# A change to a kernel

A Trainium2 kernel in raw Bass. Each change is traced through the code before it is run; then its result is given, and at the end why.

## The inputs

From the reference program:

~~~python
kernel_name = 'mk_seq_postln_d2_jaxref_r8_e1a34d'
~~~

The reference program's inputs, by name, type and shape:

~~~text
L0_attn_x: float32 [2, 512, 256]
L0_attn_Wq: float32 [256, 256]
L0_attn_Wk: float32 [256, 256]
L0_attn_Wv: float32 [256, 256]
L0_attn_Wo: float32 [256, 256]
L0_ffn_SU_ug: float32 [256]
L0_ffn_SU_dp: float32 [1024]
L0_ffn_Wscale_ug: float32 [2048]
L0_ffn_Wscale_dp: float32 [256]
L0_ffn_W_up: float32 [1024, 256]
L0_ffn_W_gate: float32 [1024, 256]
L0_ffn_W_down: float32 [256, 1024]
L1_attn_w_qkv: float32 [3072, 256]
L1_attn_w_out: float32 [256, 2048]
L1_attn_q_norm_w: float32 [64]
L1_attn_k_norm_w: float32 [64]
L1_ffn_w_gate: float32 [1024, 256]
L1_ffn_w_up: float32 [1024, 256]
L1_ffn_w_down: float32 [256, 1024]
~~~

## The kernel

This version passes the check below. Parts that the changes do not touch are left out, as marked.

~~~python
from contextlib import ExitStack
import numpy as np
import concourse.bass as bass
from concourse import mybir
ALU = mybir.AluOpType
ACT = mybir.ActivationFunctionType
AX = mybir.AxisListType
F32 = mybir.dt.float32
F32R = mybir.dt.float32r
BF16 = mybir.dt.bfloat16
P = 128
B, T, C = 2, 512, 256
KB = C // P
TT = T // P
LN_EPS = 1e-5
# ... lines 16 to 22 left out
PART_AT = [(W0_AT[kbs[0]], sum(T - kb * P for kb in kbs)) for kbs in PART_BLOCKS]
INTER = 1024
NI = INTER // P
# ... lines 26 to 29 left out
GV = GW + HD1
GN = GW + HD1
# ... lines 32 to 49 left out
RING = 6
# ... lines 51 to 154 left out
TENSOR_DRAIN = [("out1", 7, 0), ("proj1", 12, 1), ("turn1q", 9, 0), ("turn1k", 9), ("turn_p", 8, 1), ("proj1", 12, 0),
# ... lines 156 to 159 left out
    ("turn_p", 9, 3), ("out1", 8, 1), ("proj1", 14, 1), ("xt", 3, 0), ("turn1q", 11, 1), ("turn1q", 11, 0),
# ... lines 161 to 173 left out
    ("pv1", 15, 0), ("pv1", 15, 1), ("up", 1, 1), ("out1", 15, 0), ("out1", 15, 1), ("up", 1, 2), ("down", 1, 0),
    ("up", 1, 3), ("up", 1, 4), ("down", 1, 1), ("up", 1, 5), ("up", 1, 6), ("down", 1, 2), ("down", 1, 3),
    ("down", 1, 4), ("xt", 3, 1), ("up", 1, 7), ("down", 1, 5)]
SCALAR_DRAIN = [("proj1", 12, 1), ("turn1q", 9, 1), ("turn1q", 9, 0), ("turn1k", 9), ("squares", 11),
# ... lines 178 to 182 left out
    ("turn1q", 11, 0), ("proj1", 14, 1), ("xt", 3, 0), ("turn1q", 11, 1), ("turn1k", 11), ("pv1", 9, 1),
# ... lines 184 to 188 left out
    ("turn_p", 11, 3), ("chunk", ("ug1", 0)), ("exps", 12, 2), ("exps", 12, 3), ("pv1", 11, 1), ("squares", 15),
    ("turn1q", 13, 1), ("turn1q", 13, 0), ("turn_p", 12, 1), ("wout", 12), ("turn_p", 12, 2), ("turn1k", 13),
    ("turn_p", 12, 0), ("exps", 13, 0), ("turn_p", 12, 3), ("exps", 13, 1), ("pv1", 12, 0), ("exps", 13, 2),
    ("exps", 13, 3), ("chunk", ("ug1", 1)), ("turn1q", 14, 1), ("pv1", 12, 1), ("turn1k", 14), ("turn_p", 13, 1),
    ("turn1q", 14, 0), ("turn_p", 13, 0), ("wout", 13), ("exps", 14, 0), ("pv1", 13, 0), ("exps", 14, 1),
    ("turn_p", 13, 2), ("turn_p", 13, 3), ("exps", 14, 2), ("turn1q", 15, 0), ("pv1", 13, 1), ("exps", 14, 3),
    ("chunk", ("down1", 0)), ("turn1k", 15), ("turn1q", 15, 1), ("turn_p", 14, 0), ("turn_p", 14, 2),
    ("turn_p", 14, 1), ("wout", 14), ("exps", 15, 0), ("exps", 15, 1), ("turn_p", 14, 3), ("exps", 15, 2),
    ("pv1", 14, 1), ("exps", 15, 3), ("pv1", 14, 0), ("up", 1, 0), ("turn_p", 15, 0), ("chunk", ("ug1", 2)),
    ("turn_p", 15, 1), ("turn_p", 15, 3), ("wout", 15), ("turn_p", 15, 2), ("pv1", 15, 1), ("pv1", 15, 0),
    ("up", 1, 1), ("chunk", ("ug1", 3)), ("up", 1, 2), ("up", 1, 3), ("up", 1, 4), ("chunk", ("down1", 1)),
    ("up", 1, 5), ("xt", 3, 1), ("up", 1, 6), ("up", 1, 7)]
VECTOR_DRAIN = [("values1", 11), ("rope_sums", 10), ("probs", 8, 3), ("maxima", 9, 0), ("maxima", 9, 1),
    ("square_sums", 11), ("normed", 10), ("pv1", 8, 0), ("maxima", 9, 3), ("maxima", 9, 2), ("probs", 9, 0),
    ("probs", 9, 1), ("ln_add", 2, 0, 0), ("pv1", 8, 1), ("ln_stats", 2, 0, 0), ("ln_add", 2, 0, 1), ("cosines", 11),
    ("probs", 9, 2), ("ln_stats", 2, 0, 1), ("probs", 9, 3), ("values1", 12), ("ln_norm", 2, 0, 0),
    ("ln_norm", 2, 0, 1), ("rope_sums", 11), ("maxima", 10, 0), ("maxima", 10, 1), ("square_sums", 12),
    ("normed", 11), ("maxima", 10, 2), ("probs", 10, 1), ("maxima", 10, 3), ("pv1", 9, 0), ("cosines", 12),
    ("probs", 10, 0), ("probs", 10, 2), ("xt", 3, 0), ("probs", 10, 3), ("values1", 13), ("pv1", 9, 1),
# ... lines 208 to 218 left out
    ("up", 1, 0), ("pv1", 15, 1), ("pv1", 15, 0), ("up", 1, 1), ("ln_add", 2, 1, 0), ("ln_stats", 2, 1, 0),
    ("ln_add", 2, 1, 1), ("ln_stats", 2, 1, 1), ("ln_norm", 2, 1, 0), ("up", 1, 2), ("up", 1, 3), ("up", 1, 4),
    ("ln_norm", 2, 1, 1), ("up", 1, 5), ("xt", 3, 1), ("up", 1, 6), ("up", 1, 7)]
GPSIMD_DRAIN = [("sines", 11), ("wout", 8), ("rms_inverses", 11), ("ln", 2, 0), ("sines", 12), ("wout", 9),
    ("rms_inverses", 12), ("sines", 13), ("wout", 10), ("rms_inverses", 13), ("sines", 14), ("wout", 11),
    ("rms_inverses", 14), ("sines", 15), ("chunk", ("ug1", 0)), ("wout", 12), ("rms_inverses", 15),
    ("chunk", ("ug1", 1)), ("wout", 13), ("chunk", ("down1", 0)), ("wout", 14), ("chunk", ("ug1", 2)), ("wout", 15),
    ("ln", 2, 1), ("chunk", ("ug1", 3)), ("chunk", ("down1", 1))]
def between_steps():
    s = []
    for n in range(4, 10):
        s += [("up", 0, n), ("down", 0, n - 2)]
        if n == 4:
            s += [("chunk", ("msk", 0)), ("chunk", ("eye", 0)), ("rope_tables",)]
        s.append(("chunk", ("qkv", n - 4)))
    s.append(("ln", 1, 0))
    return s
def steady_steps():
    s = []
    for k in range(STEADY[0], STEADY[1]):
        s.append(("attn1", k))
# ... lines 240 to 257 stand in the diff
    with ExitStack() as ctx:
        def sem(name):
            return ctx.enter_context(nc.semaphore(name))
        def place(scope, name, shape, dt=F32):
            return scope.enter_context(nc.sbuf_tensor(name, [P] + shape, dt))
        def keep(name, shape, dt=F32):
            return place(ctx, name, shape, dt)
        xh = keep("x_t_high", [B, KB, T], F32R)
        xl = keep("x_t_low", [B, KB, T], F32R)
        xn = keep("x_rows", [B * TT, C])
        raw = keep("raw_chunks", [SLOTS, 1024])
# ... lines 269 to 273 left out
        sign_dp = keep("sign_dp", [NI])
        scale_ug = keep("scale_ug", [2 * NI])
        scale_dp = keep("scale_dp", [C])
        bias0 = keep("bias_threshold", [1])
        parity = keep("head_parity", [2])
        half = keep("minus_half", [REP * (REP + 1)])
        stats = keep("ln_stats", [TT, 6])
        mv = keep("ln_mean_var", [TT, 2])
        var_eps = keep("ln_var_eps", [TT])
        rstd = keep("ln_rstd", [TT])
        rs0 = keep("row_sums0", [TT, HG])
        ri0 = keep("row_inverse0", [TT, HG])
        with ExitStack() as s:
            ug0, dn0 = [], []
            for c in range(2):
                ug0.append(place(s, f"ug0_high_low{c}", [2, 2, 1024], F32R))
                dn0.append(place(s, f"down0_high_low{c}", [2, 1024], F32R))
            end_a = nc.sbuf_base
        with ExitStack() as s:
            place(s, "below_tree", [4096], F32)
            tree = place(s, "down_tree", [2, NI, C], F32)
        with ExitStack() as s:
# ... lines 296 to 299 left out
            wol = place(s, "wout_low", [2, 2, C], F32R)
# ... lines 301 to 303 left out
        with ExitStack() as s:
            wt = place(s, "weights_t", [2, HG, W0_COLS], F32)
            dtmp = place(s, "down_scaled", [2, 512], F32)
            pair = place(s, "ug0_sum_difference", [1024], F32)
# ... lines 308 to 316 left out
        with ExitStack() as s:
# ... lines 318 to 324 left out
            an = place(s, "out0_rows", [TT, C], F32)
# ... lines 326 to 329 left out
        with ExitStack() as s:
# ... lines 331 to 342 left out
            woh = place(s, "wout_high", [2, 2, C], F32R)
# ... lines 344 to 354 left out
        for layer, at in ((0, ffn0_at), (1, ffn1_at)):
            with ExitStack() as s:
                place(s, f"below_ffn{layer}", [(at - base_c) // 4])
                ffn_buffers.append((place(s, f"silu_gate{layer}", [2, T], F32), place(s, f"hidden{layer}", [2, T], F32),
                                    place(s, f"hidden_high{layer}", [HIDDEN_SLOTS[layer], T], F32R),
                                    place(s, f"hidden_low{layer}", [HIDDEN_SLOTS[layer], T], F32R)))
        ps = ctx.enter_context(nc.psum_tensor("psum", [P, 8, 512], F32))
        full = [sem(f"bank{i}_full") for i in range(8)]
        emptied_ = [sem(f"bank{i}_emptied") for i in range(8)]
        ch_in = [sem(f"chunk_in{i}") for i in range(SLOTS)]
        ch_hi = sem("chunk_high")
        first_in = {name: sem(f"first_half_in_{name}") for name, _ in HALVED}
        first_hi, first_lo = sem("first_halves_high"), sem("first_halves_low")
        ch_lo = {"dve": sem("chunk_low_dve"), "pool": sem("chunk_low_pool")}
        const_in = {name: sem("in_" + name) for name in
                    ("identity", "parity", "sign_ug", "sign_dp", "scale_ug", "scale_dp")}
        scales_set = sem("scales_set")
        pair_done = sem("ug0_pair_done")
        rows_in = [sem(f"x_rows_in{b}") for b in range(B)]
        tree_in = sem("tree_in")
        tables_in = sem("tables_in")
        stored = sem("rows_stored")
        bias_set = sem("bias_set")
        warm_set = sem("warm_operand_set")
        vaug_zero = sem("v0_zeroed")
        vaug_set = sem("v0_ones_set")
        half_set = sem("minus_half_set")
        vlink = sem("dve_own_order")
        plink = sem("pool_own_order")
        ln_var = sem("ln_var_ready")
        ln_rstd = sem("ln_rstd_ready")
        xn_done = sem("x_rows_ready")
        hi_done = sem("high_of_bank")
        w_mask = sem("weights0_masked")
        tree_done = sem("tree_done")
        dn_hi = sem("down0_high_done")
        dn_lo = sem("down0_low_done")
        hh_done, hl_done = sem("hidden_high_done"), sem("hidden_low_done")
        tabs_done = sem("rope_tables_done")
        sq_done, ss_done, rr_done = sem("squares_done"), sem("square_sums_done"), sem("rms_inverse_done")
        sin_done, cos_done, rope_sum = sem("sin_part_done"), sem("cos_part_done"), sem("rope_sum_done")
        qn_done = sem("roped_done")
        v1_done = sem("v1_done")
        mx_done = [sem(f"minus_max_done{c}") for c in range(TT)]
        pr_done = [sem(f"probs_done{c}") for c in range(TT)]
        job = {}
# ... lines 401 to 408 left out
        def emptied(eng, *keys):
            for key in keys:
                bank, n = job[key]
                eng.wait_ge(emptied_[bank], n + 1)
# ... lines 413 to 421 left out
        def _(pe):
            def claim(key, bank=None):
                if bank is None:
                    bank = ring_at[0] % RING
                    ring_at[0] += 1
                job[key] = (bank, fills[bank])
                if fills[bank]:
                    pe.wait_ge(emptied_[bank], fills[bank])
                fills[bank] += 1
                for out in unmarked:
                    after_out[out] = key
                unmarked.clear()
                return ps[:, bank, :], full[bank]
# ... lines 435 to 439 left out
            acc = {}
            begun = set()
            def first(step, k):
                new = (step, k) not in begun
                begun.add((step, k))
                return new
            def x_ready(layer, b):
                if layer == 0:
                    chunk_wait(pe, ("x", b))
                else:
                    emptied(pe, *[("xt", layer, b, kb) for kb in range(KB)])
            def warm(count):
                bank = ring_at[0] % RING
                if fills[bank]:
                    pe.wait_ge(emptied_[bank], fills[bank])
                pe.wait_ge(warm_set, 1)
                for _ in range(count):
                    nc.tensor.matmul(ps[:, bank, 0:256], wt[:, 0, 0, 0:P], wt[:, 0, 0, 0:256], start=True, stop=True)
            def qk0(b, m):
# ... lines 459 to 467 left out
                for z, kb in by_block if (b, m) == (0, 0) else by_operand:
# ... lines 469 to 474 left out
                    at = z * C + m * P
                    mm = three(o, (w0h[:, 0, kb, at:at + P], w0l[:, 0, kb, at:at + P]),
                               (xh[:, b, kb, :], xl[:, b, kb, :]), kb == 0, kb == KB - 1)
                    if kb == KB - 1:
                        mm.then_inc(done, 1)
            def v0(b):
                chunk_wait(pe, ("w0", 1))
                for half_ in range(2):
                    o, done = claim(("v0", b, half_))
                    for t2 in range(2):
                        t = 2 * half_ + t2
                        for kb in range(KB):
                            mm = three(o[:, t2 * C:(t2 + 1) * C],
                                       (xh[:, b, kb, t * P:(t + 1) * P], xl[:, b, kb, t * P:(t + 1) * P]),
                                       (w0h[:, 1, kb, 0:C], w0l[:, 1, kb, 0:C]), kb == 0, kb == KB - 1)
                    mm.then_inc(done, 1)
            def scores0(b, hg, part):
# ... lines 492 to 495 left out
                at = 0
                for kb in PART_BLOCKS[part]:
                    w = T - kb * P
                    keys = slice(kb * P, (kb + 1) * P)
                    for h4 in range(HG):
                        r = slice(32 * h4, 32 * h4 + 32)
                        mm = nc.tensor.matmul(heads[h4][0][:, at:at + w], k0[r, m, odd, keys], q0[r, m, kb * P:T],
                                              start=True, stop=True)
                        if kb == PART_BLOCKS[part][-1]:
                            mm.then_inc(heads[h4][1], 1)
                    at += w
            def pv0(b, hg, half_):
                n = b * NHG + hg
                if half_ == 0:
                    acc["pv0"] = claim(("pv0", b, hg), 6)
                    emptied(pe, ("v0", b, 0), ("v0", b, 1))
                    pe.wait_ge(vaug_set, 1)
                o, done = acc["pv0"]
                for kb in (2 * half_, 2 * half_ + 1):
                    pe.wait_ge(w_mask, TT * n + kb + 1)
                    for h4 in range(HG):
                        w = T - kb * P
                        mm = nc.tensor.matmul(o[32 * h4:32 * h4 + 32, kb * P:T], vaug[:, kb, 8 * (hg // 2) + 2 * h4 + hg % 2, :],
                                              wt[:, hg % 2, h4, W0_AT[kb]:W0_AT[kb] + w],
                                              start=kb == 0, stop=kb == TT - 1, skip_group_check=True)
                if half_:
                    mm.then_inc(done, 1)
            def turn0(b, hg):
                emptied(pe, ("pv0", b, hg))
                pe.wait_ge(const_in["identity"], 16)
                o, done = claim(("turn0", b, hg), 7)
                for t in range(TT):
                    mm = nc.tensor.transpose(o[:, t * P:(t + 1) * P], osb[:, t * P:(t + 1) * P], ident[:])
                mm.then_inc(done, 1)
            def at0(b):
                emptied(pe, *[("turn0", b, hg) for hg in range(NHG)])
                for kb in range(KB):
                    o, done = claim(("at0", b, kb))
                    for t in range(TT):
                        mm = nc.tensor.transpose(o[:, t * P:(t + 1) * P], an[:, t, kb * P:(kb + 1) * P], ident[:])
                    mm.then_inc(done, 1)
            def wo0(b):
                emptied(pe, *[("at0", b, kb) for kb in range(KB)])
                for half_ in range(2):
                    o, done = claim(("y", 0, b, half_))
                    for t2 in range(2):
                        t = 2 * half_ + t2
                        for kb in range(KB):
                            mm = three(o[:, t2 * C:(t2 + 1) * C],
                                       (ath[:, kb, t * P:(t + 1) * P], atl[:, kb, t * P:(t + 1) * P]),
                                       (w0h[:, 1, kb, C:2 * C], w0l[:, 1, kb, C:2 * C]), kb == 0, kb == KB - 1)
                    mm.then_inc(done, 1)
            def xt(layer, b):
                pe.wait_ge(xn_done, (layer - 1) * B + b + 1)
                for kb in range(KB):
                    o, done = claim(("xt", layer, b, kb))
                    for t in range(TT):
                        mm = nc.tensor.transpose(o[:, t * P:(t + 1) * P], xn[:, b * TT + t, kb * P:(kb + 1) * P],
                                                 ident[:])
                    mm.then_inc(done, 1)
            def prep_ug(c):
                chunk_wait(pe, ("ug0", c))
                for m in range(KB):
                    o, done = claim(("prep_ug", c, m))
                    nc.tensor.matmul(o, had[:], ph[:, m * 512:(m + 1) * 512], start=True, stop=False)
                    nc.tensor.matmul(o, had[:], pl[:, m * 512:(m + 1) * 512], start=False, stop=True).then_inc(done, 1)
            def prep_down(c):
                chunk_wait(pe, ("had", 0))
                chunk_wait(pe, ("down0", c))
                for m in range(2):
                    o, done = claim(("prep_down", c, m))
# ... lines 567 to 569 left out
            def up(layer, n):
                b, i = divmod(n, NI)
                if i == 0:
                    x_ready(1 + 2 * layer, b)
                if layer == 0:
                    emptied(pe, *[("prep_ug", i // 2, m) for m in range(KB)])
                else:
                    chunk_wait(pe, ("ug1", i // 2))
                wh, wl = [up_weights(layer, i // 2, z) for z in range(2)]
                for u in (1, 0):
                    o, done = claim(("ffn", layer, n, u))
                    for kb in range(KB):
                        at = kb * 512 + (i % 2) * 256 + u * P
# ... lines 583 to 589 stand in the diff
                    for half_ in range(2):
                        acc[half_] = claim(("y", 1 + 2 * layer, b, half_), 6 + half_)
                if layer == 0:
                    pe.wait_ge(dn_lo, i // 2 + 1)
                else:
                    chunk_wait(pe, ("down1", i // 4))
# ... lines 596 to 608 stand in the diff
                if first("proj1", k):
                    if g == 0:
                        x_ready(2, b)
                    chunk_wait(pe, ("qkv", g))
                o, done = claim(("proj1", k, t))
                for kb in range(KB):
                    mm = three(o[:, 0:GV], (xh[:, b, kb, t * P:(t + 1) * P], xl[:, b, kb, t * P:(t + 1) * P]),
                               (qkv[:, g, 0, kb * GV:(kb + 1) * GV], qkv[:, g, 1, kb * GV:(kb + 1) * GV]),
                               kb == 0, kb == KB - 1)
                mm.then_inc(done, 1)
            def turn1k(k):
                pe.wait_ge(qn_done, k + 1)
                o, done = claim(("turn1k", k))
                for t in range(TT):
                    mm = nc.tensor.transpose(o[:, t * P:(t + 1) * P], qn[:, t, REP * HD1:GN], ident[:])
                mm.then_inc(done, 1)
            def turn1q(k, hp):
                pe.wait_ge(qn_done, k + 1)
                o, done = claim(("turn1q", k, hp))
                for t in range(TT):
                    mm = nc.tensor.transpose(o[:, t * P:(t + 1) * P], qn[:, t, hp * P:(hp + 1) * P], ident[:])
                mm.then_inc(done, 1)
            def scores1(k, half_):
                chunk_wait(pe, ("eye", 0))
                banks = [claim(("scores1", k, 2 * half_ + h2)) for h2 in range(2)]
                rows = [slice(HD1 * h2, HD1 * (h2 + 1)) for h2 in range(2)]
                for h2 in range(2):
                    nc.tensor.matmul(banks[h2][0], eye2[rows[h2], :], wmask[rows[h2], half_, :], start=True, stop=False,
                                     skip_group_check=True)
                emptied(pe, ("turn1k", k), ("turn1q", k, 0), ("turn1q", k, 1))
                n = k % 2
                for q4 in range(4):
                    qb = 4 * half_ + q4
                    k0, k1 = max(0, (qb - 1) * WIN), (qb + 1) * WIN
                    at = q4 * P + P - (k1 - k0)
                    for h2 in range(2):
                        o, done = banks[h2]
                        mm = nc.tensor.matmul(o[:, at:at + k1 - k0],
                                              qt1[rows[h2], n, qb, :, :].rearrange("p a w -> p (a w)"),
                                              kt1[rows[h2], n, k0:k1], start=False, stop=True, skip_group_check=True)
                        if q4 == 3:
                            mm.then_inc(done, 1)
            def turn_p(k, c):
                pe.wait_ge(pr_done[c], k + 1)
                o, done = claim(("turn1p", k, c))
                for q in range(4):
                    mm = nc.tensor.transpose(o[:, q * P:(q + 1) * P], pr[:, c, q, :], ident[:])
                mm.then_inc(done, 1)
            def pv1(k, half_):
                if first("pv1", k):
                    pe.wait_ge(v1_done, k + 1)
                o, done = claim(("pv1", k, half_))
                emptied(pe, ("turn1p", k, 2 * half_), ("turn1p", k, 2 * half_ + 1))
                for q4 in range(4):
                    for h2 in range(2):
                        cols = slice(q4 * P, (q4 + 1) * P)
                        mm = nc.tensor.matmul(o[64 * h2:64 * h2 + 64, cols],
                                              v1[:, k % 5, 1 - q4 % 2, 2 * half_ + q4 // 2, :],
                                              prt[:, 2 * half_ + h2, cols], start=True, stop=True)
                mm.then_inc(done, 1)
            acc1 = {}
            def out1(k, half_):
                b, g = divmod(k, KV)
                if g == 0:
                    acc1[half_] = claim(("y", 2, b, half_), 6 + half_)
                if first("out1", k):
                    chunk_wait(pe, ("wout", k))
                emptied(pe, ("pv1", k, half_))
                o, done = acc1[half_]
                for t2 in range(2):
                    t = 2 * half_ + t2
                    for hp in range(2):
                        mm = three(o[:, t2 * C:(t2 + 1) * C],
                                   (ah[:, hp, t * P:(t + 1) * P], al[:, hp, t * P:(t + 1) * P]),
                                   (woh[:, k % 2, hp, :], wol[:, k % 2, hp, :]),
                                   g == 0 and hp == 0 and t2 == 0, g == KV - 1 and hp == 1,
                                   skip_group_check=True)
                if g == KV - 1:
                    mm.then_inc(done, 1)
                unmarked.append((k, half_))
            in_pass = dict(proj1=proj1, turn1k=turn1k, turn1q=turn1q, scores1=scores1, turn_p=turn_p, pv1=pv1, out1=out1)
# ... lines 690 to 693 left out
            do = dict(warm=warm, qk0=qk0, v0=v0, scores0=scores0, pv0=pv0, turn0=turn0, at0=at0, wo0=wo0, xt=xt,
                      prep_ug=prep_ug, prep_down=prep_down, up=up, down=down, attn1=attn1, **in_pass)
            for step, *args in (TENSOR_FIRST + BETWEEN + TENSOR_FILL + STEADY_STEPS
                                 + TENSOR_DRAIN + LAST):
                if step in do:
                    do[step](*args)
        def take(eng, key):
            bank, n = job[key]
            eng.wait_ge(full[bank], n + 1)
            return ps[:, bank, :], emptied_[bank]
        def filled(eng, key):
            bank, n = job[key]
            eng.wait_ge(full[bank], n + 1)
# ... lines 707 to 725 left out
        def _(sp):
            def load_half(n, kb):
# ... lines 728 to 730 left out
                sp.dma_start(raw[:, n % SLOTS, cols], dram[name][:, 0, cols]).then_inc(signal, 16)
            def load_chunk(n):
                k = LOADS[n]
                name, c = CHUNKS[k][:2]
                if n >= SLOTS:
                    chunk_wait(sp, CHUNKS[LOADS[n - SLOTS]][:2])
                sp.dma_start(raw[:, n % SLOTS, 0:CHUNK_COLS[name]],
                             dram[name][:, c % KV if name == "wout" else c, :]).then_inc(ch_in[n % SLOTS], 16)
            def load_const(tile, name):
                sp.dma_start(tile[:], dram[name]).then_inc(const_in[name], 16)
# ... lines 741 to 746 left out
            sp.dma_start(tree[:, 0].rearrange("p a b -> p (a b)"),
                         dram["down0"].rearrange("p c n -> p (c n)")).then_inc(tree_in, 16)
            load_chunk(SLOTS)
            for tile, name in ((ident, "identity"), (scale_dp, "scale_dp"), (sign_dp, "sign_dp"),
                               (scale_ug, "scale_ug"), (sign_ug, "sign_ug")):
                load_const(tile, name)
            load_chunk(SLOTS + 1)
            for b in range(B):
                rows = slice(b * TT, (b + 1) * TT)
                sp.dma_start(xn[:, rows, :], dram["x_rows"][:, rows, :]).then_inc(rows_in[b], 16)
            for n in range(SLOTS + 2, len(LOADS)):
                if CHUNKS[LOADS[n]][0] == "msk":
                    filled(sp, ("y", 0, B - 1, 1))
# ... lines 760 to 769 stand in the diff
                o, _ = take(act, key)
                hi_no[key] = len(hi_no) + 1
                if scale:
                    nc.scalar.activation(dst, o, ACT.Copy, **scale).then_inc(hi_done, 1)
                else:
                    nc.scalar.copy(dst, o).then_inc(hi_done, 1)
            def half_chunk(key):
                act.wait_ge(first_in[key[0]], 16)
                n = HALVED.index(key)
                nc.scalar.copy(chunk_target(*key)[0][:, 0:512], raw[:, n, 0:512]).then_inc(first_hi, 1)
            def chunk(key):
# ... lines 781 to 790 left out
                elif kind == "pair":
                    act.wait_ge(pair_done, c + 1)
                    src = pair[:]
                else:
                    act.wait_ge(tree_done, 1)
                    src = tree[:, 1, 4 * c:4 * c + 4, :].rearrange("p a b -> p (a b)")
# ... lines 797 to 799 left out
            def qk0(b, m):
# ... lines 801 to 803 left out
                o, _ = take(act, ("qk0", b, 1, m))
                hi_no["qk0", b, 1, m] = len(hi_no) + 1
                nc.scalar.activation(k0[:, m, 0, :], o, ACT.Copy, scale=parity[:, 0:1]).then_inc(hi_done, 1)
                o, done = take(act, ("qk0", b, 0, m))
                nc.scalar.activation(q0[:, m, :], o, ACT.Copy, scale=float(HD0) ** -0.5).then_inc(done, 1)
            def v0(b):
                act.wait_ge(vaug_zero, 1)
                for half_ in range(2):
                    o, done = take(act, ("v0", b, half_))
                    nc.scalar.copy(vaug[:, 2 * half_:2 * half_ + 2, :, 0:HD0],
                                   o.rearrange("p (t h d) -> p t h d", t=2, h=H0)).then_inc(done, 1)
            def scores0(b, hg, part):
                act.wait_ge(bias_set, 1)
                at, w = PART_AT[part]
                for h4 in (0, 2):
                    o, done = take(act, ("scores0", b, hg, part, h4))
                    nc.scalar.activation(wt[:, hg % 2, h4, at:at + w], o[:, 0:w], ACT.Relu,
                                         bias=bias0[:]).then_inc(done, 1)
            def pv0(b, hg, half_):
                if half_ == 0:
                    return
                o, done = take(act, ("pv0", b, hg))
                n = b * NHG + hg
                if n:
                    filled(act, ("turn0",) + divmod(n - 1, NHG))
                nc.scalar.copy(osb[:], o).then_inc(done, 1)
            def at0(b):
                for kb in range(KB):
                    high(("at0", b, kb), ath[:, kb, :])
            def xt(layer, b):
                for kb in range(KB):
                    high(("xt", layer, b, kb), xh[:, b, kb, :])
# ... lines 836 to 839 left out
            def prep_down(c):
                for m in range(2):
                    emptied(act, ("prep_down", c, m))
                    nc.scalar.copy(down_weights(0, c, 0)[:, m * 512:(m + 1) * 512], dtmp[:, m, :]).then_inc(dn_hi, 1)
            def up(layer, n):
                sg, hf, hh, hl = ffn_buffers[layer]
                i = n % NI
# ... lines 847 to 912 left out
            do = dict(half_chunk=half_chunk, chunk=chunk, qk0=qk0, v0=v0, scores0=scores0, pv0=pv0, at0=at0, xt=xt,
# ... lines 914 to 919 left out
        def _(dve):
            links = [0]
            def link(ins):
                links[0] += 1
                ins.then_inc(vlink, 1)
                dve.wait_ge(vlink, links[0])
            def low(key, dst, hi, o=None):
                o_, done = take(dve, key)
                dve.wait_ge(hi_done, hi_no[key])
                nc.vector.tensor_tensor(dst, o_ if o is None else o(o_), hi.bitcast(F32), ALU.subtract).then_inc(
                    done, 1)
            def half_chunk(key):
# ... lines 932 to 935 left out
                nc.vector.tensor_tensor(dst, raw[:, n, 0:512], hi.bitcast(F32), ALU.subtract).then_inc(first_lo, 1)
            def chunk(key):
# ... lines 938 to 941 left out
                if kind == "tree":
                    dve.wait_ge(tree_done, 1)
                    r = tree[:, 1, 4 * c:4 * c + 4, :].rearrange("p a b -> p (a b)")
                elif kind == "pair":
                    dve.wait_ge(pair_done, c + 1)
                    r = pair[:]
                else:
                    r = raw_chunk(dve, k)
                if key in HALVED:
                    dve.wait_ge(ch_hi, counted(k, lambda x: x[2] != "copy"))
                    hi, dst = [a[:, 512:1024] for a in chunk_target(name, c)]
                    last = nc.vector.tensor_tensor(dst, r[:, 512:1024], hi.bitcast(F32), ALU.subtract)
                elif kind != "copy":
                    dve.wait_ge(ch_hi, counted(k, lambda x: x[2] != "copy"))
                    hi, dst = chunk_target(name, c)
                    last = nc.vector.tensor_tensor(dst, r, hi.bitcast(F32), ALU.subtract)
                elif name == "had":
                    last = nc.vector.tensor_copy(had[:], r)
                elif name == "eye":
# ... lines 961 to 964 left out
            def qk0(b, m):
                if b:
                    filled(dve, ("scores0", b - 1, 2 * m + 1, 2, HG - 1))
                o, done = take(dve, ("qk0", b, 1, m))
                dve.wait_ge(hi_done, hi_no["qk0", b, 1, m])
                nc.vector.tensor_scalar(k0[:, m, 1, :], o, parity[:, 1:2], None, ALU.mult).then_inc(done, 1)
            def scores0(b, hg, part):
                at, w = PART_AT[part]
                for h4 in (1, 3):
                    o, done = take(dve, ("scores0", b, hg, part, h4))
                    nc.vector.tensor_scalar(wt[:, hg % 2, h4, at:at + w], o[:, 0:w], -ATTN_THRESHOLD, 0.0,
                                            ALU.add, ALU.max).then_inc(done, 1)
            def turn0(b, hg):
                o, done = take(dve, ("turn0", b, hg))
                ov = o.rearrange("p (t h w) -> p t h w", t=TT, h=HG)
                link(nc.vector.tensor_scalar(rs0[:], ov[:, :, :, HD0], ATTN_EPS, None, ALU.add))
                link(nc.vector.reciprocal(ri0[:], rs0[:]))
                nc.vector.tensor_tensor(
# ... lines 983 to 985 left out
                    ALU.mult).then_inc(done, 1)
            def at0(b):
                for kb in range(KB):
                    low(("at0", b, kb), atl[:, kb, :], ath[:, kb, :])
            def xt(layer, b):
                for kb in range(KB):
                    low(("xt", layer, b, kb), xl[:, b, kb, :], xh[:, b, kb, :])
            def ln_add(layer, b, half_):
                if layer == 0 and half_ == 0:
                    dve.wait_ge(rows_in[b], 16)
                o, done = take(dve, ("y", layer, b, half_))
                at = b * TT + 2 * half_
                nc.vector.tensor_tensor(xn[:, at:at + 2, :], o.rearrange("p (t c) -> p t c", t=2),
                                        xn[:, at:at + 2, :], ALU.add).then_inc(done, 1)
            def ln_stats(layer, b, half_):
                at = b * TT + 2 * half_
                emptied(dve, ("y", layer, b, half_))
                nc.vector.bn_stats(stats[:, 2 * half_, :], xn[:, at, :])
                link(nc.vector.bn_stats(stats[:, 2 * half_ + 1, :], xn[:, at + 1, :]))
                for t in (2 * half_, 2 * half_ + 1):
                    last = nc.vector.bn_aggr(mv[:, t, :], stats[:, t, :])
                if half_ or (layer, b) == (3, B - 1):
                    last.then_inc(ln_var, 1)
            def ln_norm(layer, b, half_):
                n = layer * B + b + 1 + (half_ if (layer, b) == (3, B - 1) else 0)
                dve.wait_ge(ln_var, n)
                dve.wait_ge(ln_rstd, n)
                for t in (2 * half_, 2 * half_ + 1):
                    at = b * TT + t
                    last = nc.vector.tensor_scalar(xn[:, at, :], xn[:, at, :], mv[:, t, 0:1], rstd[:, t:t + 1],
# ... lines 1016 to 1021 stand in the diff
                    ln_stats(layer, b, half_)
                for half_ in range(2):
                    ln_norm(layer, b, half_)
            def prep_ug(c):
                dve.wait_ge(const_in["sign_ug"], 16)
                for m in range(KB):
                    key = ("prep_ug", c, m)
                    o, done = take(dve, key)
                    dve.wait_ge(hi_done, hi_no[key])
                    cols = slice(m * 512, (m + 1) * 512)
                    nc.vector.scalar_tensor_tensor(out=up_weights(0, c, 1)[:, cols], in0=o, scalar=sign_ug[:, m:m + 1],
                                                   in1=up_weights(0, c, 0)[:, cols].bitcast(F32), op0=ALU.mult,
                                                   op1=ALU.subtract).then_inc(done, 1)
            def prep_down(c):
                dve.wait_ge(const_in["sign_dp"], 16)
                dve.wait_ge(scales_set, 1)
                for m in range(2):
                    o, done = take(dve, ("prep_down", c, m))
                    if c:
                        dve.wait_ge(dn_lo, m + 1)
                    for j in range(2):
                        i = 4 * c + 2 * m + j
                        last = nc.vector.scalar_tensor_tensor(
                            out=dtmp[:, m, j * C:(j + 1) * C], in0=o[:, j * C:(j + 1) * C], scalar=sign_dp[:, i:i + 1],
                            in1=scale_dp[:], op0=ALU.mult, op1=ALU.mult)
                    last.then_inc(done, 1)
            def up(layer, n):
# ... lines 1049 to 1053 left out
                i, nn = n % NI, layer * B * NI + n
                o, done = take(dve, ("ffn", layer, n, 0))
                emptied(dve, ("ffn", layer, n, 1))
                sc = scale_ug[:, i:i + 1] if layer == 0 else 1.0
                nc.vector.scalar_tensor_tensor(out=hf[:, n % 2, :], in0=o, scalar=sc, in1=sg[:, n % 2, :],
                                               op0=ALU.mult, op1=ALU.mult).then_inc(done, 1)
                dve.wait_ge(hh_done, nn + 1)
                nc.vector.tensor_tensor(hl[:, slot, :], hf[:, n % 2, :], hh[:, slot, :].bitcast(F32),
                                        ALU.subtract).then_inc(hl_done, 1)
            def rope_tables():
                dve.wait_ge(tables_in, 32)
                for z, tab in enumerate((cos5, sin5)):
                    for t in range(TT):
                        angle = ctab[:, z, t, :].rearrange("p (a d) -> p a d", a=1)
                        for h0, h1, by in ((0, REP, float(HD1) ** -0.5), (REP, REP + 1, 1.0)):
                            cols = slice(h0 * HD1, h1 * HD1)
                            last = nc.vector.scalar_tensor_tensor(
                                out=tab[:, t, cols].rearrange("p (h d) -> p h d", d=HD1),
                                in0=nw[:, z, cols].rearrange("p (h d) -> p h d", d=HD1), scalar=by,
                                in1=angle.to_broadcast([P, h1 - h0, HD1]), op0=ALU.mult, op1=ALU.mult)
                last.then_inc(tabs_done, 1)
            def values1(k):
                slot, r = k % 5, qraw[:, k % 2]
                for t in range(TT):
                    emptied(dve, ("proj1", k, t))
# ... lines 1079 to 1086 left out
            def cosines(k):
                if k:
                    dve.wait_ge(qn_done, k)
                for t in range(TT):
                    emptied(dve, ("proj1", k, t))
                if k == 0:
                    dve.wait_ge(tabs_done, 1)
                nc.vector.tensor_tensor(rot1[:], qraw[:, k % 2, :, 0:GW], cos5[:], ALU.mult).then_inc(cos_done, 1)
            def square_sums(k):
# ... lines 1096 to 1098 left out
                nc.vector.tensor_reduce(ssq[:].rearrange("p (t h) -> p t h", t=TT),
                                        sq[:].rearrange("p t (h d) -> p t h d", d=HD1), AX.X, ALU.add).then_inc(
                                            ss_done, 1)
            def rope_sums(k):
                dve.wait_ge(cos_done, k + 1)
                dve.wait_ge(sin_done, k + 1)
                nc.vector.tensor_tensor(rot1[:], rot1[:], rot2[:], ALU.add).then_inc(rope_sum, 1)
            def normed(k):
                dve.wait_ge(rope_sum, k + 1)
                dve.wait_ge(rr_done, k + 1)
                if k == 0:
                    filled(dve, ("ffn", 0, NI + 3, 0))
# ... lines 1111 to 1115 left out
                nc.vector.tensor_tensor(
                    qn[:, :, REP * HD1:GN].rearrange("p t (a d) -> p t a d", a=2),
                    rot1[:, :, REP * HD1:GW].rearrange("p t (a d) -> p t a d", a=1).to_broadcast([P, TT, 2, HD1]),
                    inverse[:, :, REP:REP + 1, :].to_broadcast([P, TT, 2, HD1]), ALU.mult)
                nc.vector.tensor_tensor(
                    qn[:, :, 0:REP * HD1].rearrange("p t (h d) -> p t h d", d=HD1),
                    rot1[:, :, 0:REP * HD1].rearrange("p t (h d) -> p t h d", d=HD1),
                    inverse[:, :, 0:REP, :].to_broadcast([P, TT, REP, HD1]), ALU.mult).then_inc(qn_done, 1)
            def probs(k, c):
                emptied(dve, ("scores1", k, c))
                link(nc.vector.reciprocal(pinv[:, c, :], psum1[:, c, :]))
                nc.vector.tensor_tensor(pr[:, c], pr[:, c],
                                        pinv[:, c, :].rearrange("p (q a) -> p q a", a=1).to_broadcast([P, 4, P]),
                                        ALU.mult).then_inc(pr_done[c], 1)
            def maxima(k, c):
                o, done = take(dve, ("scores1", k, c))
                nc.vector.tensor_reduce(negm[:, c, :], o.rearrange("p (q w) -> p q w", q=4), AX.X, ALU.max,
                                        negate=True).then_inc(mx_done[c], 1)
            def pv1(k, half_):
                cols = slice(half_ * 256, (half_ + 1) * 256)
                low(("pv1", k, half_), al[:, :, cols].rearrange("p hp (q w) -> p q hp w", q=4),
                    ah[:, :, cols].rearrange("p hp (q w) -> p q hp w", q=4),
                    lambda o: o.rearrange("p (q hp w) -> p q hp w", q=4, hp=2))
            in_pass = dict(pv1=pv1, maxima=maxima, probs=probs, cosines=cosines,
                           square_sums=square_sums, normed=normed, values1=values1, rope_sums=rope_sums)
            def attn1(k):
# ... lines 1142 to 1148 stand in the diff
            nc.vector.memset(vaug[:], 0.0).then_inc(vaug_zero, 1)
            dve.wait_ge(vaug_zero, 1)
            nc.vector.memset(vaug[:, :, :, HD0:HD0 + 1], 1.0).then_inc(vaug_set, 1)
            def tree_step():
                for name in ("scale_ug", "scale_dp"):
                    dve.wait_ge(const_in[name], 16)
                nc.vector.tensor_scalar(scale_ug[:], scale_ug[:], float(C) ** -0.5, None, ALU.mult)
                nc.vector.tensor_scalar(scale_dp[:], scale_dp[:], float(INTER) ** -0.5, None,
                                        ALU.mult).then_inc(scales_set, 1)
            do["scales"] = tree_step
            for step, *args in (VECTOR_FIRST + BETWEEN + VECTOR_FILL + STEADY_STEPS
                                 + VECTOR_DRAIN + LAST):
                if step in do:
                    do[step](*args)
        @block.gpsimd
        def _(pool):
            links = [0]
            def link(ins):
                links[0] += 1
                ins.then_inc(plink, 1)
                pool.wait_ge(plink, links[0])
            def tree_step(n, z):
# ... lines 1171 to 1173 left out
                a = tree[:, n % 2].rearrange("p (g z s) c -> p g z (s c)", z=2, s=st)
                o = tree[:, 1 - n % 2].rearrange("p (g z s) c -> p g z (s c)", z=2, s=st)
                last = nc.gpsimd.tensor_tensor(o[:, :, z, :], a[:, :, 0, :], a[:, :, 1, :],
                                               ALU.subtract if z else ALU.add)
                if (n, z) == (2, 1):
                    last.then_inc(tree_done, 1)
                elif z:
                    link(last)
            def pair_step(c):
# ... lines 1183 to 1185 left out
                nc.gpsimd.tensor_tensor(pair[:, 0:512], r[:, 0:512], r[:, 512:1024], ALU.add)
                nc.gpsimd.tensor_tensor(pair[:, 512:1024], r[:, 0:512], r[:, 512:1024], ALU.subtract).then_inc(
                    pair_done, 1)
            def chunk(key):
# ... lines 1190 to 1196 left out
                nc.gpsimd.tensor_tensor(dst, r, hi.bitcast(F32), ALU.subtract).then_inc(ch_lo["pool"], 1)
            def scores0(b, hg, part):
                emptied(pool, *[("scores0", b, hg, part, h4) for h4 in range(HG)])
# ... lines 1200 to 1203 left out
            def prep_down(c):
                for m in range(2):
                    cols = slice(m * 512, (m + 1) * 512)
                    pool.wait_ge(dn_hi, 2 * c + m + 1)
                    nc.gpsimd.tensor_tensor(down_weights(0, c, 1)[:, cols], dtmp[:, m, :],
                                            down_weights(0, c, 0)[:, cols].bitcast(F32),
                                            ALU.subtract).then_inc(dn_lo, 1)
            def ln(layer, b):
                pool.wait_ge(ln_var, layer * B + b + 1)
                link(nc.gpsimd.tensor_scalar(var_eps[:], mv[:, :, 1], LN_EPS, None, ALU.add))
                nc.gpsimd.tensor_tensor(rstd[:], var_eps[:], half[:, 0:TT], ALU.pow).then_inc(ln_rstd, 1)
            def ln_half(half_):
                two = slice(2 * half_, 2 * half_ + 2)
# ... lines 1217 to 1222 stand in the diff
                if k:
                    pool.wait_ge(rope_sum, k)
                else:
                    pool.wait_ge(tabs_done, 1)
                rv = qraw[:, k % 2, :, 0:GW].rearrange("p t (h z d) -> p t h z d", h=REP + 1, z=2)
                sv = sin5[:].rearrange("p t (h z d) -> p t h z d", h=REP + 1, z=2)
                ov = rot2[:].rearrange("p t (h z d) -> p t h z d", h=REP + 1, z=2)
                for z in range(2):
                    last = nc.gpsimd.tensor_tensor(ov[:, :, :, z, :], rv[:, :, :, 1 - z, :], sv[:, :, :, z, :], ALU.mult)
                last.then_inc(sin_done, 1)
            def rms_inverses(k):
                pool.wait_ge(ss_done, k + 1)
                if k >= 2:
                    pool.wait_ge(qn_done, k - 1)
                r = rr[:, k % 2, :]
                link(nc.gpsimd.tensor_scalar(r, ssq[:], 1.0 / HD1, RMS_EPS, ALU.mult, ALU.add))
                nc.gpsimd.tensor_tensor(r, r, half[:], ALU.pow).then_inc(rr_done, 1)
            def wout(k):
                chunk(("wout", k))
            in_pass = dict(sines=sines, rms_inverses=rms_inverses, wout=wout)
            def attn1(k):
# ... lines 1244 to 1250 stand in the diff
            for step, *args in (GPSIMD_FIRST + BETWEEN + GPSIMD_FILL + STEADY_STEPS
                                 + GPSIMD_DRAIN + LAST):
                if step in do:
                    do[step](*args)
def constants():
    f = np.float32
    p = np.arange(P)
    had = np.array([[(-1.0) ** bin(i & j).count("1") for j in range(P)] for i in range(P)], f)
    q, j = np.arange(WIN)[:, None], np.arange(P)[None, :]
    near = (j > q) & (j <= q + WIN)
# ... lines 1261 to 1279 left out
def kernel(L0_attn_x, L0_attn_Wq, L0_attn_Wk, L0_attn_Wv, L0_attn_Wo, L0_ffn_SU_ug, L0_ffn_SU_dp, L0_ffn_Wscale_ug,
# ... lines 1281 to 1303 left out
    arrays = dict(constants())
    arrays.update({
        "x": x.reshape(B, T, KB, P).transpose(3, 0, 2, 1).reshape(P, B, KB * T),
# ... lines 1307 to 1314 left out
        "sign_dp": a(L0_ffn_SU_dp).reshape(NI, P).T,
        "scale_ug": a(L0_ffn_Wscale_ug).reshape(2 * NI, P).T,
        "scale_dp": np.broadcast_to(a(L0_ffn_Wscale_dp), (P, C)),
        "norm_w": np.broadcast_to(norm_w, (P, 2, GW)),
        "x_rows": x.reshape(B * TT, P, C).transpose(1, 0, 2),
# ... lines 1320 to 1326 left out
    out = nc.dram_tensor("out", (B, T, C), F32, kind="ExternalOutput").ap()
# ... lines 1328 to 1330 left out
~~~

## The check

Each version is built for the chip and then run in the instruction-level simulator with its race detector on. The run must end, and the outputs must be finite and agree with the reference within bounds. A version can fail by a data race, a semaphore race, a deadlock, NaN or inf, wrong values, a read of memory that it has not written, or a refusal by the build. The simulator fills memory that was never written with NaN and refuses most reads of bytes that still belong to an earlier tile.

## Change 1, to the kernel above

~~~diff
--- before.py
+++ after.py
@@ -240,18 +240,20 @@
         if k in FFN1_AT:
             s.append(("chunk", FFN1_CHUNKS[FFN1_AT.index(k)]))
     return s
+LATE = range(B * NI - 5, B * NI)
 def last_steps():
     s = []
     for n in range(8, B * NI):
         s.append(("up", 1, n))
-        if n != 12:
-            s.append(("down", 1, n - 2 if n < 12 else n - 3))
+        done = {8: 6, 9: 7, 10: 8, 11: 9, 13: 10}.get(n)
+        if done is not None:
+            s.append(("down", 1, done))
         if n == NI + 1:
             s.append(("ln", 3, 0))
-    for half_ in range(2):
-        s += [("down", 1, n, half_) for n in range(B * NI - 3, B * NI)]
-        s += [("ln_add", 3, 1, half_), ("ln_stats", 3, 1, half_), ("ln_half", half_)]
-    s += [("ln_norm", 3, 1, half_) for half_ in range(2)]
+    for rows in ((0, 1), (2,), (3,)):
+        s += [("down", 1, n, rows) for n in LATE]
+    s += [("ln_add", 3, 1, 0), ("ln_stats", 3, 1, 0), ("ln_half", 0), ("row_stats", 2), ("row_stats", 3),
+          ("ln_norm", 3, 1, 0), ("row_norm", 2), ("row_norm", 3)]
     return s
 BETWEEN, STEADY_STEPS, LAST = between_steps(), steady_steps(), last_steps()
 def post_ln_two_layers(nc, dram, out):
@@ -583,7 +585,7 @@
                         mm = three(o, (wh[:, at:at + P], wl[:, at:at + P]), (xh[:, b, kb, :], xl[:, b, kb, :]),
                                    kb == 0, kb == KB - 1)
                     mm.then_inc(done, 1)
-            def down(layer, n, *halves):
+            def down(layer, n, rows=range(TT)):
                 hh, hl = ffn_buffers[layer][2:]
                 b, i = divmod(n, NI)
                 if i == 0:
@@ -596,13 +598,17 @@
                 pe.wait_ge(hl_done, layer * B * NI + n + 1)
                 slot, at = n % HIDDEN_SLOTS[layer], (i % 4) * C
                 dh, dl = [down_weights(layer, i // 4, z) for z in range(2)]
-                for t in [2 * half_ + t2 for half_ in halves or range(2) for t2 in range(2)]:
-                    o, done = acc[t // 2]
+                alone = rows == (3,)
+                if alone and n == LATE[0]:
+                    acc["late"] = claim(("late", 3))
+                for t in rows:
+                    o, done = acc["late" if alone else t // 2]
                     mm = three(o[:, (t % 2) * C:(t % 2) * C + C],
                                (hh[:, slot, t * P:(t + 1) * P], hl[:, slot, t * P:(t + 1) * P]),
                                (dh[:, at:at + C], dl[:, at:at + C]),
-                               i == 0 and t % 2 == 0, i == NI - 1, skip_group_check=True)
-                    if i == NI - 1 and t % 2:
+                               i == 0 and t % 2 == 0 or alone and n == LATE[0], i == NI - 1,
+                               skip_group_check=True)
+                    if i == NI - 1 and (t % 2 or rows == (2,)):
                         mm.then_inc(done, 1)
             def proj1(k, t):
                 b, g = divmod(k, KV)
@@ -760,10 +766,10 @@
                     sp.dma_start(ctab[:], dram["cos_sin"]).then_inc(tables_in, 16)
                     sp.dma_start(nw[:], dram["norm_w"]).then_inc(tables_in, 16)
                 load_chunk(n)
-            for n, (t0, t1) in enumerate(((0, TT), (TT, TT + 2), (TT + 2, 2 * TT))):
+            for n, (t0, t1) in enumerate(((0, TT), (TT, TT + 2), (TT + 2, TT + 3), (TT + 3, 2 * TT))):
                 sp.wait_ge(xn_done, 3 * B + n + 1)
                 sp.dma_start(out[:, t0:t1, :], xn[:, t0:t1, :]).then_inc(stored, 16)
-            sp.wait_ge(stored, 16 * 3)
+            sp.wait_ge(stored, 16 * 4)
         @block.scalar
         def _(act):
             def high(key, dst, **scale):
@@ -1016,6 +1022,24 @@
                                                    ALU.subtract, ALU.mult)
                 if half_ or (layer, b) == (3, B - 1):
                     last.then_inc(xn_done, 1)
+            def row_stats(t):
+                at = (B - 1) * TT + t
+                if t == 2:
+                    ln_add(3, B - 1, 1)
+                    emptied(dve, ("y", 3, B - 1, 1))
+                else:
+                    o, done = take(dve, ("late", 3))
+                    nc.vector.tensor_tensor(xn[:, at, :], o[:, C:2 * C], xn[:, at, :], ALU.add).then_inc(done, 1)
+                    emptied(dve, ("late", 3))
+                link(nc.vector.bn_stats(stats[:, t, :], xn[:, at, :]))
+                nc.vector.bn_aggr(mv[:, t, :], stats[:, t, :]).then_inc(ln_var, 1)
+            def row_norm(t):
+                n = 4 * B + t - 1
+                dve.wait_ge(ln_var, n)
+                dve.wait_ge(ln_rstd, n)
+                at = (B - 1) * TT + t
+                nc.vector.tensor_scalar(xn[:, at, :], xn[:, at, :], mv[:, t, 0:1], rstd[:, t:t + 1],
+                                        ALU.subtract, ALU.mult).then_inc(xn_done, 1)
             def ln(layer, b):
                 for half_ in range(2):
                     ln_add(layer, b, half_)
@@ -1142,7 +1166,7 @@
                 for step, behind, *part in VECTOR_PASS:
                     if has(k - behind):
                         in_pass[step](k - behind, *part)
-            do = dict(half_chunk=half_chunk, chunk=chunk, qk0=qk0, scores0=scores0, turn0=turn0, at0=at0, xt=xt, ln=ln, ln_add=ln_add, ln_stats=ln_stats, ln_norm=ln_norm,
+            do = dict(half_chunk=half_chunk, chunk=chunk, qk0=qk0, scores0=scores0, turn0=turn0, at0=at0, xt=xt, ln=ln, ln_add=ln_add, ln_stats=ln_stats, ln_norm=ln_norm, row_stats=row_stats, row_norm=row_norm,
                       prep_ug=prep_ug, prep_down=prep_down, up=up, rope_tables=rope_tables, attn1=attn1, **in_pass)
             nc.vector.memset(wt[:, 0, 0, 0:256], 0.0).then_inc(warm_set, 1)
             nc.vector.memset(bias0[:], -ATTN_THRESHOLD).then_inc(bias_set, 1)
@@ -1217,6 +1241,10 @@
                 pool.wait_ge(ln_var, 4 * B + half_)
                 link(nc.gpsimd.tensor_scalar(var_eps[:, two], mv[:, two, 1], LN_EPS, None, ALU.add))
                 nc.gpsimd.tensor_tensor(rstd[:, two], var_eps[:, two], half[:, 0:2], ALU.pow).then_inc(ln_rstd, 1)
+            def row_stats(t):
+                pool.wait_ge(ln_var, 4 * B + t - 1)
+                link(nc.gpsimd.tensor_scalar(var_eps[:, t:t + 1], mv[:, t, 1:2], LN_EPS, None, ALU.add))
+                nc.gpsimd.tensor_tensor(rstd[:, t:t + 1], var_eps[:, t:t + 1], half[:, 0:1], ALU.pow).then_inc(ln_rstd, 1)
             def sines(k):
                 for t in range(TT):
                     emptied(pool, ("proj1", k, t))
@@ -1244,7 +1272,7 @@
                 for step, behind, *part in GPSIMD_PASS:
                     if has(k - behind):
                         in_pass[step](k - behind, *part)
-            do = dict(tree=tree_step, pair=pair_step, chunk=chunk, scores0=scores0, prep_down=prep_down, ln=ln, ln_half=ln_half,
+            do = dict(tree=tree_step, pair=pair_step, chunk=chunk, scores0=scores0, prep_down=prep_down, ln=ln, ln_half=ln_half, row_stats=row_stats,
                       attn1=attn1, **in_pass)
             nc.gpsimd.memset(half[:], -0.5).then_inc(half_set, 1)
             pool.wait_ge(half_set, 1)
~~~

### Trace

1. Hunks in order.
 - `last_steps`: the `down` order for layer 1 becomes 6, 7, 8, 9, 10, then `LATE = range(11, 16)` in three row passes. New steps are `row_stats` and `row_norm`.
 - `down` signature: `rows` replaces `halves`.
 - `down` body: rows `(3,)` go to a ring bank under key `("late", 3)`. The start and increment conditions change.
 - Sync queue: four stores instead of three, with `stored` at 64.
 - Vector: `row_stats` and `row_norm` touch `xn`, `stats`, `mv`, `rstd`, `ln_var`, `ln_rstd`, `xn_done` and `vlink`.
 - Vector and gpsimd dictionaries gain the names. Gpsimd gains `row_stats` on `var_eps`, `rstd` and `half`.

2. Schedule by hand. n=8: up 8, down 6. n=9: up 9, down 7, then `("ln", 3, 0)`. n=10: up 10, down 8. n=11: up 11, down 9. n=12: up 12 only. n=13: up 13, down 10. n=14 and n=15: up only. Then `(0, 1)` runs 11 to 15, `(2,)` runs 11 to 15, and `(3,)` runs 11 to 15. Each row thus receives n=8..10 from full downs and n=11..15 once from a late pass, so no contribution is lost or doubled.

3. Hidden slots. Down 11 now comes after up 15, where formerly it came before it. Could up 15 overwrite the hidden block of 11? `slot = n % HIDDEN_SLOTS[layer]`, and the value of `HIDDEN_SLOTS` and the guard lines in `up` are left out. The printed drain gives evidence: `("up", 1, 5), ("up", 1, 6), ("down", 1, 2)` puts up 6 on the queue while 2, 3, 4, 5 and 6 are all unconsumed, which is five live blocks. The late set 11 to 15 is also five. With five slots up 6 needed down 1, queued before up 5. Up 15 needs down 10, queued before up 14; up 14 needs down 9, queued at n=11; up 13 needs down 8, queued at n=10. The distance is never shorter than what the drain already has. The unseen value stays the residual risk.

4. PSUM accumulation for row 3. Bank 7 columns 256:512 hold n=8..10 for t=3. The late bank holds n=11..15 for t=3. Does any reader join them? `row_stats(2)` calls `ln_add(3, B - 1, 1)`, which adds all of bank 7 to `xn[:, 6:8, :]`. That includes the partial sum of row 3. `row_stats(3)` then adds `o[:, C:2 * C]` of the late bank to `xn[:, 7, :]`. Both pieces arrive exactly once, and only fp32 rounding order moves.

5. Start flags. For the late bank the start argument is `alone and n == LATE[0]`, true at n=11 only. The Trainium skill's PSUM page says a start clears bits over the whole 2 KiB bank and overwrites, and later matmuls add where the bit is set. Only columns 256:512 of the late bank are written afterwards, and only those are read. In bank 7 there is no new start, since `i == 0` holds for n=8 alone, so bits set by n=8 survive. The t=3 columns in bank 7 never see `stop`. Is that a read of an unfinished group? The same page says the stop flag has no observable effect on trn2 and permits a synchronised read of a partial sum. `skip_group_check=True` is carried as well.

6. Increments at n=15, where `i == 7`. Rows `(0, 1)`: t=1 increments `full[6]` once. Rows `(2,)`: `rows == (2,)` increments `full[7]` once. Rows `(3,)`: t=3 increments the late bank once. For default rows, t=1 and t=3 increment as before, and `range(TT) == (3,)` is false. The t=3 writes of n=10 into bank 7 precede its increment in matmul program order, so the wait covers them too.

7. Bank conflict. While Vector reads bank 6, TensorE writes bank 7. While Vector reads bank 7, TensorE writes the late bank. `claim` with no bank argument uses `ring_at[0] % RING` with `RING = 6`, so the late bank lies in 0..5. It waits `emptied_[bank] >= fills[bank]`, covering the last ffn reader of that bank. That reader works without any late down, so no cycle forms. The job key is recorded in the tensor block, which is printed before the vector block that uses it.

8. `ln_var` counts. Seven increments exist after layer 3, batch 0. `ln_stats(3, 1, 0)` makes 8, and `ln_half(0)` waits `4 * B + 0 = 8`. `row_stats(2)` makes 9 and gpsimd waits `8 + 2 - 1 = 9`. `row_stats(3)` makes 10 and gpsimd waits 10. `ln_rstd` follows at 8, 9 and 10. `ln_norm(3, 1, 0)` uses n=8, `row_norm(2)` 9, `row_norm(3)` 10. Each semaphore has one producing engine, so no other increment can meet a wait.

9. Vector hazards inside `row_stats`. For t=2, `ln_add` increments the emptied semaphore and `emptied(dve, ("y", 3, B - 1, 1))` waits before `bn_stats`. For t=3, row 7 was written by that same `ln_add`, already waited for. The second add is followed by `emptied(dve, ("late", 3))`. `link` sits between `bn_stats` and `bn_aggr`. The add has a single PSUM input, fp32, and an SBUF output, which is legal.

10. Cross-engine overlap on small arrays. Gpsimd reads `mv[:, 2, 1:2]` while Vector may write `mv[:, 3, :]`; the bytes are disjoint. Gpsimd writes `rstd[:, 3:4]` while Vector reads `rstd[:, 2:3]`; also disjoint. The overwrite of `rstd[:, 2:3]` against the batch 0 read is closed by the wait on `ln_var` 9, incremented later on Vector, a strict FIFO. Gpsimd's own read after write of `var_eps` goes through `link`. `half[:, 0:1]` was set at the start behind `half_set`, and the operands are all SBUF `[P, 1]`.

11. Stores. `xn_done` is 7 after `ln(3, 0)`, 8 after `ln_norm(3, 1, 0)`, whose increment still fires through `(layer, b) == (3, B - 1)`, then 9 and 10. The waits are `3 * B + n + 1` = 7, 8, 9, 10, with slices 0:4, 4:6, 6:7, 7:8. Each slice is final at its count. Four stores give 64, equal to `16 * 4`, and only the full total is waited on.

12. Dispatch. `row_stats` is in the vector and gpsimd dictionaries, `row_norm` in the vector one, and neither in the printed tensor one. The scalar dictionary is partly left out, but no scalar work is needed. `down1` waits are `i // 4`: 0 for n=11, 1 for 12 to 15, both resident chunks.

13. Weighing. No fault followed from the printed lines. The riskiest new access is the late read of the hidden block of n=11 after up 15. The five-live pattern `("up", 1, 6), ("down", 1, 2)` in the drain supports it, though the slot count is unseen. The next riskiest is the split sum of row 3, closed by the two adds in `row_stats`. The forecast is a pass; if that fails, the likely form would be a race on the hidden slots.

Verdict before the run: it passes the check (chance of passing: 88 in 100).

### Result

The version passed the check. It also gave the right result on a Trainium2 chip.

## Why change 1 passed

A near version failed with a data race:

~~~text
PsumBankConflict: PSUM bank conflict (core 0): DVE READ(psum) and the earlier PE WRITE(psum) both use PSUM bank 7, partitions 0-31, and nothing orders them: the earlier instruction is PE instruction #3085 and engine DVE is only synchronized with PE instructions through #3070.
Prior Instruction I-4377 :  PE Matmult out=[dt.float32@psum_set+3840:[[4096, 128], [1, 256]]] in=[dt.float32r@down1_1_high_low_set+768:[[2048, 128], [1, 256]], dt.float32r@hidden_low1_set+1920:[[3072, 128], [1, 128]]] start_tensor_calc=False stop_tensor_calc=True tile_size=(128, 128) tile_position=(0, 0)  update:S[bank7_full]++1
[cut]
~~~

From that version to this one (the hunks that bear on the fault; one other is left out):

~~~diff
--- before.py
+++ after.py
@@ -387,5 +387,4 @@
         ln_rstd = sem("ln_rstd_ready")
         xn_done = sem("x_rows_ready")
-        row2_full, row2_added = sem("last_row2_full"), sem("last_row2_added")
         hi_done = sem("high_of_bank")
         w_mask = sem("weights0_masked")
@@ -600,14 +599,16 @@
                 slot, at = n % HIDDEN_SLOTS[layer], (i % 4) * C
                 dh, dl = [down_weights(layer, i // 4, z) for z in range(2)]
+                alone = rows == (3,)
+                if alone and n == LATE[0]:
+                    acc["late"] = claim(("late", 3))
                 for t in rows:
-                    o, done = acc[t // 2]
+                    o, done = acc["late" if alone else t // 2]
                     mm = three(o[:, (t % 2) * C:(t % 2) * C + C],
                                (hh[:, slot, t * P:(t + 1) * P], hl[:, slot, t * P:(t + 1) * P]),
                                (dh[:, at:at + C], dl[:, at:at + C]),
-                               i == 0 and t % 2 == 0, i == NI - 1, skip_group_check=True)
-                    if i == NI - 1 and t % 2:
+                               i == 0 and t % 2 == 0 or alone and n == LATE[0], i == NI - 1,
+                               skip_group_check=True)
+                    if i == NI - 1 and (t % 2 or rows == (2,)):
                         mm.then_inc(done, 1)
-                    elif rows == (2,) and i == NI - 1:
-                        mm.then_inc(row2_full, 1)
             def proj1(k, t):
                 b, g = divmod(k, KV)
@@ -1024,14 +1025,11 @@
             def row_stats(t):
                 at = (B - 1) * TT + t
-                bank, n = job["y", 3, B - 1, 1]
-                o = ps[:, bank, (t - 2) * C:(t - 1) * C]
                 if t == 2:
-                    dve.wait_ge(row2_full, 1)
-                    nc.vector.tensor_tensor(xn[:, at, :], o, xn[:, at, :], ALU.add).then_inc(row2_added, 1)
-                    dve.wait_ge(row2_added, 1)
+                    ln_add(3, B - 1, 1)
+                    emptied(dve, ("y", 3, B - 1, 1))
                 else:
-                    dve.wait_ge(full[bank], n + 1)
-                    nc.vector.tensor_tensor(xn[:, at, :], o, xn[:, at, :], ALU.add).then_inc(emptied_[bank], 1)
-                    emptied(dve, ("y", 3, B - 1, 1))
+                    o, done = take(dve, ("late", 3))
+                    nc.vector.tensor_tensor(xn[:, at, :], o[:, C:2 * C], xn[:, at, :], ALU.add).then_inc(done, 1)
+                    emptied(dve, ("late", 3))
                 link(nc.vector.bn_stats(stats[:, t, :], xn[:, at, :]))
                 nc.vector.bn_aggr(mv[:, t, :], stats[:, t, :]).then_inc(ln_var, 1)
~~~

The risky point is bank 7, where Vector starts on row 2 while TensorE still has row 3 to accumulate. `acc["late" if alone else t // 2]` sends the row 3 pass to a bank from `claim(("late", 3))`, which lies in banks 0 to 5 because `RING = 6`. After the matmul incremented under `rows == (2,)`, TensorE writes bank 7 no more, so the `take` in `ln_add(3, B - 1, 1)` covers every write there.

The near version kept row 3 in bank 7 and let Vector read row 2's columns after `row2_full`. Its message names PE #3085 writing bank 7 with `update:S[bank7_full]++1`, while DVE is synchronized only through #3070. The gap of 15 fits the row 3 pass: five values of n at three matmuls each. The reader is likely the `row_stats(2)` add. Disjoint columns do not help: the PSUM skill page says engines must be kept apart by bank and quadrant, and the message applies that.

The sum stays whole. Row 3's n=8..10 part in bank 7 enters `xn` through `ln_add`, and its n=11..15 part through `o[:, C:2 * C]`. The late bank's start fires once, at `n == LATE[0]`. The chip result was right as well; the near version on a chip is not run.

The trace in hindsight. Step 7 decided it, by placing the late bank in 0..5 and noting that TensorE writes there while Vector reads bank 7. Steps 4 to 6 supply the rest: both parts added once, one start at n=11, one increment per bank. Recounted and holding: `ln_var` 8, 9, 10; `xn_done` 7 to 10; `stored` 64; five live hidden blocks. 

Step 3 rested on the left-out `HIDDEN_SLOTS` value and the guards in `up`, inferred from the drain order. The pass settles that this order neither deadlocks nor races in the simulator. Step 12 leaned on the partly printed scalar dictionary and on both down chunks staying resident; the pass settles those too.

To carry over. When a reader is let in before the whole accumulation is done, check that the remaining matmuls write a different PSUM bank or quadrant, or wait for that reader, since different columns of one bank still collide when nothing orders them, and that the parts split across banks are each added once.
